# Naming pass over the Vector engine's layer-constant marker tile and the block index passed through the attention step functions

A Trainium2 kernel in raw Bass, reviewed for correctness before it was run.

## The reference

~~~python
import numpy as np
import jax
import jax.numpy as jnp
def _softmax(x, axis=-1):
    return jax.nn.softmax(x, axis=axis)
def _gelu(x):
    return jax.nn.gelu(x, approximate=True)
def _silu(x):
    return jax.nn.silu(x)
def _sigmoid(x):
    return jax.nn.sigmoid(x)
def _layernorm(x, axis=-1, eps=1e-05):
    m = jnp.mean(x, axis=axis, keepdims=True)
    v = jnp.var(x, axis=axis, keepdims=True)
    return (x - m) / jnp.sqrt(v + eps)
def _scatter_add(tgt, idx, src, axis=0):
    return tgt.at[idx].add(src)
def _segment_sum(src, seg, n):
    return jax.ops.segment_sum(src, seg, n)
kernel_name = 'mk_gnn_resnorm_d1_gnn_r8_137008'
def setup_inputs(seed: int=0):
    np.random.seed(seed)
    _w = jnp.asarray
    def _rec_inputs():
        import jax
        import jax.numpy as jnp
        _gk = jax.random.key(seed)
        x = -0.0006008 + 1.001 * jax.random.normal(jax.random.fold_in(_gk, 1), (6250, 128), jnp.float32)
        src = jax.random.randint(jax.random.fold_in(_gk, 2), (100000,), 0, 6250, jnp.int32)
        dst = jax.random.randint(jax.random.fold_in(_gk, 3), (100000,), 0, 6250, jnp.int32)
        _o = jnp.argsort(dst, stable=True)
        src = src[_o]
        dst = dst[_o]
        edge_type_32 = jax.random.randint(jax.random.fold_in(_gk, 12), (100000,), 0, 32, jnp.int32)
        node_type_16 = jax.random.randint(jax.random.fold_in(_gk, 13), (6250,), 0, 16, jnp.int32)
        return (x, src, dst, edge_type_32, node_type_16)
    x, src, dst, edge_type_32, node_type_16 = _rec_inputs()
    def _L0_gnn_setup():
        import jax, jax.numpy as jnp
        import numpy as np
        N = 2500
        E = 40000
        DIN = 128
        HID = 128
        H = 8
        HS = HID // H
        NT = 16
        RT = 32
        L = 2
        OUT = 128
        SQRT_D = float(np.sqrt(HS))
        def typed_linear(x, t, W):
            y_all = jnp.einsum('nd,tdo->nto', x, W)
            return jnp.take_along_axis(y_all, t[:, None, None], axis=1)[:, 0]
        def edge_softmax(a, dst, n):
            amax = jax.ops.segment_max(a, dst, num_segments=n)
            ex = jnp.exp(a - amax[dst])
            s = jax.ops.segment_sum(ex, dst, num_segments=n)
            return ex / s[dst]
        def gt_layer(x, ntype, etype, src, dst, Wk, Wq, Wv, Wa, Watt, Wmsg, pri, skip, g, b):
            n = x.shape[0]
            k = typed_linear(x, ntype, Wk).reshape(n, H, HS)
            q = typed_linear(x, ntype, Wq).reshape(n, H, HS)
            v = typed_linear(x, ntype, Wv).reshape(n, H, HS)
            kT = jnp.einsum('nhd,htdo->nhto', k, Watt)
            vT = jnp.einsum('nhd,htdo->nhto', v, Wmsg)
            kw = kT[src, :, etype]
            m = vT[src, :, etype]
            a = jnp.einsum('ehd,ehd->eh', kw, q[dst]) * pri[:, etype].T / SQRT_D
            att = edge_softmax(a, dst, n)
            msg = (m * att[:, :, None]).reshape(-1, H * HS)
            hag = jax.ops.segment_sum(msg, dst, num_segments=n)
            h = jax.nn.silu(typed_linear(hag, ntype, Wa))
            alpha = jax.nn.sigmoid(skip[ntype])[:, None]
            h = h * alpha + x * (1.0 - alpha)
            mu = jnp.mean(h, axis=-1, keepdims=True)
            var = jnp.mean((h - mu) ** 2, axis=-1, keepdims=True)
            return (h - mu) * jax.lax.rsqrt(var + 1e-05) * g + b
        key = jax.random.key(seed)
        ks = jax.random.split(key, 16)
        f32 = jnp.float32
        return {'x': jax.random.normal(ks[0], (N, DIN), f32), 'ntype': jax.random.randint(ks[1], (N,), 0, NT), 'etype': jax.random.randint(ks[2], (E,), 0, RT), 'src': jax.random.randint(ks[3], (E,), 0, N), 'dst': jax.random.randint(ks[4], (E,), 0, N), 'Wk': jax.random.normal(ks[5], (L, NT, DIN, HID), f32) / np.sqrt(DIN), 'Wq': jax.random.normal(ks[6], (L, NT, DIN, HID), f32) / np.sqrt(DIN), 'Wv': jax.random.normal(ks[7], (L, NT, DIN, HID), f32) / np.sqrt(DIN), 'Wa': jax.random.normal(ks[8], (L, NT, HID, HID), f32) / np.sqrt(HID), 'Watt': jax.random.normal(ks[9], (L, H, RT, HS, HS), f32) / np.sqrt(HS), 'Wmsg': jax.random.normal(ks[10], (L, H, RT, HS, HS), f32) / np.sqrt(HS), 'pri': jnp.ones((L, H, RT), f32), 'skip': jnp.ones((L, NT), f32), 'ln_g': jnp.ones((L, HID), f32), 'ln_b': jnp.zeros((L, HID), f32), 'ff_w': jax.random.normal(ks[11], (HID, OUT), f32) / np.sqrt(HID), 'ff_b': jnp.zeros((OUT,), f32)}
    _L0_gnn_all = _L0_gnn_setup()
    _L0_gnn_in = {k: v for k, v in _L0_gnn_all.items() if k in ('Wk', 'Wq', 'Wv', 'Wa', 'Watt', 'Wmsg', 'pri', 'skip', 'ln_g', 'ln_b', 'ff_w', 'ff_b')}
    del _L0_gnn_all
    return {'x': x, 'src': src, 'dst': dst, 'edge_type_32': edge_type_32, 'node_type_16': node_type_16, 'L0_gnn_Wk': _L0_gnn_in['Wk'], 'L0_gnn_Wq': _L0_gnn_in['Wq'], 'L0_gnn_Wv': _L0_gnn_in['Wv'], 'L0_gnn_Wa': _L0_gnn_in['Wa'], 'L0_gnn_Watt': _L0_gnn_in['Watt'], 'L0_gnn_Wmsg': _L0_gnn_in['Wmsg'], 'L0_gnn_pri': _L0_gnn_in['pri'], 'L0_gnn_skip': _L0_gnn_in['skip'], 'L0_gnn_ln_g': _L0_gnn_in['ln_g'], 'L0_gnn_ln_b': _L0_gnn_in['ln_b'], 'L0_gnn_ff_w': _L0_gnn_in['ff_w'], 'L0_gnn_ff_b': _L0_gnn_in['ff_b']}
def reference(x, src, dst, edge_type_32, node_type_16, L0_gnn_Wk, L0_gnn_Wq, L0_gnn_Wv, L0_gnn_Wa, L0_gnn_Watt, L0_gnn_Wmsg, L0_gnn_pri, L0_gnn_skip, L0_gnn_ln_g, L0_gnn_ln_b, L0_gnn_ff_w, L0_gnn_ff_b):
    import jax
    import jax.numpy as jnp
    def _L0_gnn_ref(x, ntype, etype, src, dst, Wk, Wq, Wv, Wa, Watt, Wmsg, pri, skip, ln_g, ln_b, ff_w, ff_b):
        import jax, jax.numpy as jnp
        import numpy as np
        N = 2500
        E = 40000
        DIN = 128
        HID = 128
        H = 8
        HS = HID // H
        NT = 16
        RT = 32
        L = 2
        OUT = 128
        SQRT_D = float(np.sqrt(HS))
        def typed_linear(x, t, W):
            y_all = jnp.einsum('nd,tdo->nto', x, W)
            return jnp.take_along_axis(y_all, t[:, None, None], axis=1)[:, 0]
        def edge_softmax(a, dst, n):
            amax = jax.ops.segment_max(a, dst, num_segments=n)
            ex = jnp.exp(a - amax[dst])
            s = jax.ops.segment_sum(ex, dst, num_segments=n)
            return ex / s[dst]
        def gt_layer(x, ntype, etype, src, dst, Wk, Wq, Wv, Wa, Watt, Wmsg, pri, skip, g, b):
            n = x.shape[0]
            k = typed_linear(x, ntype, Wk).reshape(n, H, HS)
            q = typed_linear(x, ntype, Wq).reshape(n, H, HS)
            v = typed_linear(x, ntype, Wv).reshape(n, H, HS)
            kT = jnp.einsum('nhd,htdo->nhto', k, Watt)
            vT = jnp.einsum('nhd,htdo->nhto', v, Wmsg)
            kw = kT[src, :, etype]
            m = vT[src, :, etype]
            a = jnp.einsum('ehd,ehd->eh', kw, q[dst]) * pri[:, etype].T / SQRT_D
            att = edge_softmax(a, dst, n)
            msg = (m * att[:, :, None]).reshape(-1, H * HS)
            hag = jax.ops.segment_sum(msg, dst, num_segments=n)
            h = jax.nn.silu(typed_linear(hag, ntype, Wa))
            alpha = jax.nn.sigmoid(skip[ntype])[:, None]
            h = h * alpha + x * (1.0 - alpha)
            mu = jnp.mean(h, axis=-1, keepdims=True)
            var = jnp.mean((h - mu) ** 2, axis=-1, keepdims=True)
            return (h - mu) * jax.lax.rsqrt(var + 1e-05) * g + b
        h = x
        for l in range(L):
            h = gt_layer(h, ntype, etype, src, dst, Wk[l], Wq[l], Wv[l], Wa[l], Watt[l], Wmsg[l], pri[l], skip[l], ln_g[l], ln_b[l])
        return h @ ff_w + ff_b
    x = _layernorm(x + _L0_gnn_ref(x, node_type_16, edge_type_32, src, dst, L0_gnn_Wk, L0_gnn_Wq, L0_gnn_Wv, L0_gnn_Wa, L0_gnn_Watt, L0_gnn_Wmsg, L0_gnn_pri, L0_gnn_skip, L0_gnn_ln_g, L0_gnn_ln_b, L0_gnn_ff_w, L0_gnn_ff_b), axis=-1)
    return x
_drawn_inputs = setup_inputs
def setup_inputs(seed=0):
    import zlib
    import numpy as np
    out = dict(_drawn_inputs(seed))
    spreads = {'L0_gnn_pri': (1.0, 0.2),
     'L0_gnn_skip': (1.0, 0.2),
     'L0_gnn_ln_g': (1.0, 0.2),
     'L0_gnn_ln_b': (0.0, 0.1),
     'L0_gnn_ff_b': (0.0, 0.1)}
    factors = {}
    for name, (base, spread) in spreads.items():
        noise = np.random.default_rng([zlib.crc32(name.encode()), seed]).standard_normal(out[name].shape)
        drawn = base * np.exp(spread * noise) if base else spread * noise
        out[name] = jnp.asarray(drawn.astype(out[name].dtype))
    for name, factor in factors.items():
        out[name] = (out[name] * factor).astype(out[name].dtype)
    return out
~~~

## The kernel before

This version passed the check below.

Parts that the change does not touch are left out, as marked.

~~~python
import numpy as np
import concourse.bass as bass
from concourse import mybir
from contextlib import ExitStack
P = 128
N, E, D, H, HS, RT, NT, L = 6250, 100000, 128, 8, 16, 32, 16, 2
NTILES = -(-N // P)
NPAD = NTILES * P
SORTED_TILES = NTILES - 1 + NT
GROUP = 4
GROUPS = SORTED_TILES // GROUP
EPP = -(-E // P)
ETILES = EPP
EROWS = ETILES + 2
BLOCK = 32
NBLOCKS = -(-(ETILES + NTILES - 1) // BLOCK)
SLOTS = NBLOCKS * BLOCK
SCOLS = -(-SLOTS // P)
CHUNKS = P // H
PER_CHUNK = BLOCK // CHUNKS
CLEN = PER_CHUNK * P
QUAD = 4
QPB = BLOCK // QUAD
NQUADS = NBLOCKS * QPB
FIRST_WEIGHED = 4
FIRST_SUMMED = FIRST_WEIGHED + 1
BIG = 1.0e30
NO_NODE = 8192.0
NO_DST = 20000.0
EPS = 1e-5
X_PART = [0, 0, 0, 1, 1, 1, 2, 2]
W_PART = [0, 1, 2, 0, 1, 2, 0, 1]
PARTS = len(X_PART)
Z_BANK, OUT_BANK = (1, 7), (3, 4)
TABLE_ROW = 2 * D
PREP_COLUMNS = 11264
RHS0 = D - H
SUMC = H + D
def gnn_kernel(nc, x, src, dst, etype, ntype, Wk, Wq, Wv, Wa, Watt, Wmsg, pri, skip, ln_g, ln_b, ff_w, ff_b, out):
    F32, I32, BF16 = mybir.dt.float32, mybir.dt.int32, mybir.dt.bfloat16
    ALU, ACT, AX = mybir.AluOpType, mybir.ActivationFunctionType, mybir.AxisListType
    PE_, DVE_ = mybir.EngineType.PE, mybir.EngineType.DVE
    ctx = ExitStack()
    with ctx:
        def sb(name, shape, dt):
            return ctx.enter_context(nc.sbuf_tensor(name, shape, dt))
        def sem(name):
            return ctx.enter_context(nc.semaphore(name))
        def dram(name, shape, dt):
            return nc.dram_tensor(name, shape, dt).ap()
# ... lines 51 to 94 left out
        rows = region_a[:, :].rearrange("p (r s n) -> p r s n", r=2, s=BLOCK)
        onehots = region_b[:, :].rearrange("p (r s n) -> p r s n", r=2, s=BLOCK)
        stage = region_a[:, :].rearrange("p (r t n) -> p r t n", r=2, t=RT)
        rb16 = region_b[:, :].bitcast(BF16)
        spare = sums[:, :].rearrange("p c n -> p (c n)")
        kvq = spare[:, 0:12 * D].rearrange("p (r n) -> p r n", r=4)
        resid1, resid2 = spare[:, 12 * D:15 * D], spare[:, 15 * D:18 * D]
        rel_f = spare[:, 0:L * 1024].rearrange("p (l n) -> p l n", l=L)
        rel_r = spare[:, 2048:3072]
        rel_p = spare[:, 3072:6144].bitcast(BF16).rearrange("p (l k w n) -> p l k w n", l=L, k=2, w=3)
        rel_pri = spare[:, 6144:6208].rearrange("p (l t) -> p l t", l=L)
        w_rel = rb16[:, 0:8192].rearrange("p (k n) -> p k n", k=2 * H)
        x_spread = rb16[:, 8192:12288].rearrange("p (r k w d) -> p r k w d", r=2, k=2 * H, w=PARTS)
        x_spreadT = rb16[:, 12288:16384].rearrange("p (r k n) -> p r k n", r=2, k=2 * H)
        def take(base, w, shape):
            v = region_a[:, base:base + w]
            return v.rearrange("p (r a b) -> p r a b", r=2, a=shape[0]), base + w
        o = 0
        g_in, o = take(o, 2 * GROUP * D, (GROUP, D))
        g_res, o = take(o, 2 * GROUP * D, (GROUP, D))
        g_x, o = take(o, 2 * GROUP * D, (GROUP, D))
        g_inT, o = take(o, 2 * GROUP * D, (GROUP, D))
        g_th, o = take(o, 2 * GROUP * D, (GROUP, D))
        g_h, o = take(o, 2 * GROUP * D, (GROUP, D))
        tile_is_type = region_a[:, o:o + SORTED_TILES * NT].rearrange("p (i t) -> p i t", t=NT)
        o = PREP_COLUMNS
        g_hn, o = take(o, 2 * GROUP * D, (GROUP, D))
        g_hnT, o = take(o, 2 * GROUP * D, (GROUP, D))
        g_out, o = take(o, 2 * GROUP * 3 * D, (GROUP, 3 * D))
        junk2 = sb("junk2", [1, 1], F32)
        bn_in = sb("bn_in", [P, 2, GROUP, 6], F32)
        mean_var = sb("mean_var", [P, 2, GROUP, 2], F32)
        var_eps = sb("var_eps", [P, 2, 2, GROUP], F32)
        rstd = sb("rstd", [P, 2, 2, GROUP], F32)
        out_mean_var = sb("out_mean_var", [P, 2, GROUP, 2], F32)
        out_shift = sb("out_shift", [P, 2, GROUP], F32)
        block_keys = sb("block_keys", [P, 2, BLOCK], I32)
        onehotT = sb("onehotT", [P, 2, QUAD, P], BF16)
        prod = sb("prod", [P, 2, QUAD, D], F32)
        score = sb("score", [P, 2, BLOCK, H], F32)
        masked = sb("masked", [P, PER_CHUNK, CHUNKS, H], F32)
        flags = sb("flags", [P, 2, 2, CLEN], F32)
        first_seg = sb("first_seg", [P, CLEN], F32)
        last_seg = sb("last_seg", [P, CLEN], F32)
        fwd = sb("fwd", [P, CLEN], F32)
        bwd = sb("bwd", [P, CLEN], F32)
        edge_max = sb("edge_max", [P, CLEN], F32)
        below_max = sb("below_max", [P, BLOCK, H], F32)
        carry_in = sb("carry_in", [1, 2, 2, H, CHUNKS + 1], F32)
        carry_out = sb("carry_out", [1, 2, H, CHUNKS + 1], F32)
        carry_rows = sb("carry_rows", [1, 2, CHUNKS, H], F32)
        chunk_carry = sb("chunk_carry", [P, 2], F32)
        carried = sb("carried", [1, H], F32)
        lower = sb("lower", [1, H], F32)
        cross_hot = sb("cross_hot", [1, P], F32)
        rescale = sb("rescale", [P, H], F32)
        recip = prod[:, :].rearrange("p r s d -> p (r s d)")[:, 0:NTILES * H].rearrange("p (c h) -> p c h", h=H)
        bank = [ctx.enter_context(nc.psum_tensor(f"bank{i}", [P, 512], F32)) for i in range(8)]
        pool_const = sem("pool_const")
# ... lines 154 to 164 left out
        prep_done, nodes_ready = sem("prep_done"), sem("nodes_ready")
        layer_const_in, alpha_exp, layer_const_ready = sem("layer_const_in"), sem("alpha_exp"), sem("layer_const_ready")
        weights_in = sem("weights_in")
        rel_in, rel_split, parts_stored, w_rel_in = sem("rel_in"), sem("rel_split"), sem("parts_stored"), sem("w_rel_in")
# ... lines 169 to 184 left out
        q_psum, prod_ready, score_ready = sem("q_psum"), sem("prod_ready"), sem("score_ready")
        flags_in = [sem(f"flags_in{i}") for i in range(2)]
        masked_ready, masked_T, scans_ready = sem("masked_ready"), sem("masked_T"), sem("scans_ready")
        chunk_rows, carry_ready, carry_T, max_ready, max_T = (sem("chunk_rows"), sem("carry_ready"), sem("carry_T"),
# ... lines 189 to 254 left out
        ALL_FULL = E // EPP
        LAST_EDGES = E - ALL_FULL * EPP
        NFULL = N // NTILES
        LAST_NODES = N - NFULL * NTILES
# ... lines 259 to 265 left out
        def is_block(b):
            return not isinstance(b, int) or 0 <= b < NBLOCKS
        def wait(eng, semaphore, value):
            if not (isinstance(value, int) and value <= 0):
                eng.wait_ge(semaphore, value)
        class Chain:
            def __init__(self, eng, semaphore):
                self.eng, self.semaphore, self.n = eng, semaphore, 0
            def step(self, instruction):
                instruction.then_inc(self.semaphore, 1)
                self.n = self.n + 1
# ... lines 277 to 292 left out
        HALF_GROUPS = GROUPS // 2
        AGG_PARTS = [slice(k * NTILES // 4, (k + 1) * NTILES // 4) for k in range(4)]
        FOURS = NTILES // 4
# ... lines 296 to 300 left out
        def _(sp):
            def load_weights(ph):
                if ph > 0:
                    for half in (slice(0, NT // 2), slice(NT // 2, NT)):
                        sp.dma_start(w_a[:, half, :], Wa[ph - 1, half].rearrange("t d o -> d t o")).then_inc(weights_in, 16)
                    sp.dma_start(row_const[:, 0, :], ln_g[ph - 1:ph, :].to_broadcast([P, D])).then_inc(layer_const_in, 16)
                    sp.dma_start(row_const[:, 1, :], ln_b[ph - 1:ph, :].to_broadcast([P, D])).then_inc(layer_const_in, 16)
                    sp.dma_start(row_const[:, 2, :], ff_b.unsqueeze(0).to_broadcast([P, D])).then_inc(layer_const_in, 16)
                    sp.dma_start(alpha_t[:, :], skip[ph - 1:ph, :].to_broadcast([P, NT])).then_inc(layer_const_in, 16)
                if ph < 2:
                    for k, w in enumerate((Wq, Wk, Wv)):
                        for half in (slice(0, NT // 2), slice(NT // 2, NT)):
                            sp.dma_start(w_qkv[:, half, k * D:(k + 1) * D], w[ph, half].rearrange("t d o -> d t o")).then_inc(weights_in, 16)
                else:
                    sp.dma_start(w_ff, ff_w).then_inc(weights_in, 16)
# ... lines 316 to 418 left out
            def attend(l):
                def load_flags(i, par):
                    for k in range(2):
                        rows_ = flag_rows[k, bass.ds((2 * i + par) * BLOCK, BLOCK), :]
                        source = bc(rows_.rearrange("(j i) e -> j (i e)", i=PER_CHUNK), 1, H)
                        sp.dma_start(flags[:, par, k, :], source).then_inc(flags_in[par], 16)
                def blocks(i):
                    for par in range(2):
                        b = 2 * i + par
                        wait(sp, scans_ready, b + (l * NBLOCKS - 1))
                        load_flags(i, par)
                repeat(sp, NBLOCKS // 2, blocks)
                sp.wait_ge(q_psum, NQUADS * (l + 1))
                load_weights(l + 1)
# ... lines 433 to 443 left out
        def _(pool):
# ... lines 445 to 508 left out
            def build_table(l):
                pool.wait_ge(prep_done, 1)
                def tile(i, k):
# ... lines 512 to 518 left out
                    pool.sem_inc(passed, 1)
                    chain.step(nc.gpsimd.tensor_copy(x_spread[:, par, :, 0:3, :], bc(kv, 2, 3)))
                    chain.wait()
                    chain.step(nc.gpsimd.tensor_tensor(r1, kv, x_spread[:, par, :, 0, :], ALU.subtract))
                    chain.wait()
                    pool.sem_inc(passed, 1)
                    chain.step(nc.gpsimd.tensor_copy(x_spread[:, par, :, 3:6, :], bc(r1, 2, 3)))
                    chain.wait()
                    chain.step(nc.gpsimd.tensor_tensor(r2, r1, x_spread[:, par, :, 3, :], ALU.subtract))
                    chain.wait()
                    pool.sem_inc(passed, 1)
# ... lines 530 to 535 left out
            def attend(l):
                for par in range(2):
                    pool.wait_ge(table_stored[par], 16 * stage_uses(l + 1, 0, par))
                def gather(b, par, q):
# ... lines 540 to 543 left out
                    if q == 0:
                        pool.wait_ge(keys_ready, b + (l * NBLOCKS + 1))
                    pool.sem_inc(passed, 1)
                    for s in range(QUAD):
# ... lines 548 to 550 left out
                for b in range(2):
                    for q in range(QPB):
                        gather(b, b, q)
                with pool.Fori(1, NBLOCKS // 2) as i:
                    for par in range(2):
                        for q in range(QPB):
# ... lines 557 to 563 left out
        def _(act):
# ... lines 565 to 572 left out
            def typed(ph):
# ... lines 574 to 584 left out
                def scale_res(i, par):
                    g = 2 * i + par
                    act.wait_ge(res_in[par], 16 * i + (16 * (ph - 1) * HALF_GROUPS + 16))
                    act.wait_ge(layer_const_ready, ph)
                    for t in range(GROUP):
                        ins = nc.scalar.activation(g_res[:, par, t], g_res[:, par, t], ACT.Copy,
# ... lines 591 to 630 left out
            def build_table(l):
                def tile(i, k):
                    c = 4 * i + k
                    par = k % 2
                    for half in range(2):
                        act.wait_ge(spread_T, 2 * c + (2 * l * NTILES + half + 1))
                        wait(act, table_psum, 16 * c + (16 * l * NTILES - 16))
                        nc.scalar.copy(x_spreadT[:, par, half * H:(half + 1) * H, :],
                                       bank[half][:, :].bitcast(BF16).rearrange("p (k n) -> p k n", k=H)).then_inc(spreadT_ready, 1)
                    wait(act, table_stored[par], 32 * i + 16 * stage_uses(l, 0, k))
                    for n in range(0, 2 * H, 2):
# ... lines 642 to 649 left out
            def attend(l):
                def keys(b, par):
                    nc.scalar.copy(block_keys[:, par, :], key_of[:, bass.ds(b * BLOCK, BLOCK)]).then_inc(keys_ready, 1)
                def mark(b, par, q):
# ... lines 654 to 656 left out
                    for s in range(QUAD):
                        chain.step(nc.scalar.activation(onehots[:, par, q * QUAD + s], iota_free[:, :], ACT.Abs,
                                                        bias=minus_dst[:, bass.ds(b * BLOCK + (q * QUAD + s), 1)]))
                    chain.wait()
# ... lines 661 to 667 left out
                def turned(b, par, q):
# ... lines 669 to 671 left out
                    nc.scalar.copy(onehotT[:, q % 2], bank[0][:, :].rearrange("p (s e) -> p s e", s=QUAD)).then_inc(onehotT_ready, 1)
                def block_of(b, par):
                    for q in range(QPB):
                        if is_block(b):
# ... lines 676 to 682 left out
                        if q == 4 and is_block(b - 1):
                            before = b + (l * NBLOCKS - 1)
                            act.wait_ge(below_ready, before + 1)
                            nc.scalar.activation(rows[:, 1 - par, :, RHS0:D], below_max[:, :, :], ACT.Exp).then_inc(exp_ready, 1)
# ... lines 687 to 696 left out
                for q in range(2):
                    turned(0, 0, q)
                block_of(0, 0)
                start = chain.n
                block_of(1, 1)
                block_of(2, 0)
                per = chain.n - start
                with act.Fori(1, NBLOCKS // 2 - 1) as i:
                    chain.n = i * per + start
                    block_of(2 * i + 1, 1)
                    block_of(2 * i + 2, 0)
                chain.n = start + per * (NBLOCKS // 2 - 1)
                block_of(NBLOCKS - 1, 1)
                block_of(NBLOCKS, 0)
            typed(0)
            for l in range(L):
# ... lines 713 to 716 left out
        def _(pe):
# ... lines 718 to 797 left out
            def build_table(l):
                pe.wait_ge(w_rel_in, 16 * 2 * PARTS * (l + 1))
                def tile(i, j):
                    c = 4 * i + j
                    par = j % 2
                    pe.wait_ge(spread_ready, c + (l * NTILES + 1))
                    for half in range(2):
                        wait(pe, spreadT_ready, 2 * c + (2 * l * NTILES + half - 1))
                        for k in range(H):
                            ins = nc.tensor.transpose(bank[half][:, :].bitcast(BF16)[:, k * P:(k + 1) * P],
                                                      x_spread[:, par, half * H + k].rearrange("p w d -> p (w d)"), identb[:, :])
                        ins.then_inc(spread_T, 1)
                    for k in range(2 * H):
# ... lines 811 to 820 left out
            def attend(l):
# ... lines 822 to 843 left out
                def sum_quad(b, par, q):
                    quad = b * QPB + (l * NQUADS + q)
                    pe.wait_ge(weighted, quad + 1)
                    for pair in range(2):
                        wait(pe, sum_added, 4 * quad + (2 * pair - 2))
                        for s in range(2):
                            slot = q * QUAD + 2 * pair + s
                            ins = nc.tensor.matmul(bank[5 + pair][:, s * SUMC:(s + 1) * SUMC], onehots[:, par, slot],
                                                   rows[:, par, slot, RHS0:TABLE_ROW], start=True, stop=True)
                        ins.then_inc(sum_psum, 1)
                def block_of(b, par):
                    before = b + (l * NBLOCKS - 1)
                    for q in range(QPB):
                        if is_block(b - 1) and q == FIRST_SUMMED:
# ... lines 858 to 902 left out
                fetch_q(0, 0, 0, slot_tiles(0, 0))
                block_of(0, 0)
                block_of(1, 1)
                block_of(2, 0)
                with pe.Fori(1, NBLOCKS // 2 - 1) as i:
                    block_of(2 * i + 1, 1)
                    block_of(2 * i + 2, 0)
                block_of(NBLOCKS - 1, 1)
                block_of(NBLOCKS, 0)
                for q in range(FIRST_SUMMED):
                    sum_quad(*late_quad(NBLOCKS + 1, 1, q, FIRST_SUMMED))
            typed(0)
            for l in range(L):
# ... lines 916 to 919 left out
        def _(dve):
            v = nc.vector
            chain = Chain(dve, dve_chain)
            def link(instruction):
                chain.step(instruction)
                chain.wait()
            def split_relations(l):
# ... lines 927 to 995 left out
            for d in range(NTILES - 1):
                if d >= 2:
                    chain.wait(chain.n - 1)
                chain.step(v.tensor_scalar((junk, junk_b)[d % 2], dst_f, float(P * (d + 1)), None, ALU.is_lt, ALU.add,
                                           accum_out=bounds[:, d:d + 1]))
            chain.wait()
# ... lines 1002 to 1028 left out
            for k in range(2):
                link(v.tensor_tensor(s_a, srow[:, :, 1, :], srow[:, :, 2 + k, :], ALU.not_equal))
                link(v.tensor_tensor(s_flag[:, k], s_a, s_valid, ALU.mult))
            link(v.tensor_tensor(cross_col, s_valid[:, :, 0], s_flag[:, 0, :, 0], ALU.subtract))
            link(v.scalar_tensor_tensor(slot_no, s_loc[:, :, 0], 1.0, cross_col, ALU.add, ALU.mult))
            link(v.tensor_scalar(cross_col, slot_no, -1.0, None, ALU.add))
            link(v.tensor_scalar(s_flag, s_flag, -BIG, None, ALU.mult))
            v.tensor_scalar(s_valid, s_valid, BIG, -BIG, ALU.mult, ALU.add).then_inc(slot_calc, 1)
            for c in range(SCOLS):
                cols = slice(c * P, (c + 1) * P)
                dve.wait_ge(slot_T, c + 1)
                v.tensor_copy(key_of[:, cols], bank[7][:, 0:P])
                v.tensor_scalar(minus_dst[:, cols], bank[7][:, P:2 * P], -1.0, None, ALU.mult)
                v.tensor_copy(invalid[:, cols], bank[7][:, 2 * P:3 * P])
                v.tensor_copy(crossing[:, c * (P // BLOCK):(c + 1) * (P // BLOCK)],
                              bank[7][0:1, 3 * P:4 * P].rearrange("o (b s) -> o b s", s=BLOCK)[:, :, 0])
                v.tensor_copy(dst_tile[:, cols], bank[1][0:1, 0:P]).then_inc(slot_copied, 1)
            dve.wait_ge(slot_copied, SCOLS)
            dve.wait_ge(flags_stored, 32)
            v.memset(junk[:, 0:1], 0.0).then_inc(prep_done, 1)
            def layer_constants(l):
                dve.wait_ge(alpha_exp, l + 1)
                link(v.tensor_scalar(alpha_t[:, :], alpha_t[:, :], 1.0, None, ALU.add))
                v.tensor_tensor(tile_is_type, bc(type_of_tile[:, :], 2, NT), bc(type_no[:, :], 1, SORTED_TILES), ALU.is_equal)
                link(v.reciprocal(alpha_t[:, :], alpha_t[:, :]))
                link(v.tensor_tensor(tile_is_type, tile_is_type, bc(alpha_t[:, :], 1, SORTED_TILES), ALU.mult))
                link(v.tensor_reduce(half_alpha[:, :], tile_is_type, AX.X, ALU.add))
                link(v.tensor_scalar(one_less_alpha[:, :], half_alpha[:, :], -1.0, 1.0, ALU.mult, ALU.add))
                link(v.tensor_scalar(half_alpha[:, :], half_alpha[:, :], 0.5, None, ALU.mult))
                v.memset(junk2[:, :], 0.0).then_inc(layer_const_ready, 1)
            def statistics(par, kind, tiles, mean_var_, ready):
                for t in range(GROUP):
                    chain.step(v.bn_stats(bn_in[:, par, t, :], tiles(t)))
                chain.wait()
                dve.sem_inc(passed, 1)
                for t in range(GROUP):
                    chain.step(v.bn_aggr(mean_var_[:, par, t, :], bn_in[:, par, t, :]))
                chain.wait()
                v.tensor_scalar(var_eps[:, par, kind], mean_var_[:, par, :, 1], EPS, None, ALU.add).then_inc(ready, 1)
            def typed(ph):
                if ph > 0:
                    layer_constants(ph - 1)
                def combine(i, par):
                    g = 2 * i + par
                    z = bank[Z_BANK[par]][:, :].rearrange("p (t d) -> p t d", t=GROUP)
                    hh, res = g_h[:, par], g_res[:, par]
                    wait(dve, hn_ready, g + ((ph - 1) * GROUPS - 1))
                    dve.wait_ge(tanh_done, g + ((ph - 1) * GROUPS + 1))
                    v.scalar_tensor_tensor(hh, g_th[:, par], 1.0, z, ALU.add, ALU.mult).then_inc(z_used, 1)
                    dve.wait_ge(z_used, g + ((ph - 1) * GROUPS + 1))
                    dve.wait_ge(res_scaled, g + ((ph - 1) * GROUPS + 1))
                    for t in range(GROUP):
                        chain.step(v.scalar_tensor_tensor(hh[:, t], hh[:, t], half_alpha[:, bass.ds(g * GROUP + t, 1)], res[:, t],
                                                          ALU.mult, ALU.add))
                    chain.wait()
                    statistics(par, 0, lambda t: hh[:, t], mean_var, var_ready)
                def centre(i, par):
                    g = 2 * i + par
                    hh, hn = g_h[:, par], g_hn[:, par]
                    dve.wait_ge(rstd_ready, g + ((ph - 1) * GROUPS + 1))
                    for t in range(GROUP):
                        chain.step(v.tensor_scalar(hh[:, t], hh[:, t], mean_var[:, par, t, 0:1], rstd[:, par, 0, t:t + 1],
                                                   ALU.subtract, ALU.mult))
                    chain.wait()
# ... lines 1093 to 1147 left out
            def attend(l):
                def multiply(b, par, q):
                    quad = b * QPB + (l * NQUADS + q)
                    dve.wait_ge(rows_in[q], 64 * b + 64 * (l * NBLOCKS + 1))
                    dve.wait_ge(q_psum, quad + 1)
                    v.tensor_tensor(prod[:, q % 2], bank[1 + q % 2][:, :].rearrange("p (s d) -> p s d", s=QUAD),
                                    rows[:, par, q * QUAD:(q + 1) * QUAD, 0:D], ALU.mult).then_inc(prod_ready, 1)
                def head_sums(b, par, q):
                    quad = b * QPB + (l * NQUADS + q)
                    dve.wait_ge(prod_ready, quad + 1)
                    v.tensor_reduce(score[:, par, q * QUAD:(q + 1) * QUAD, :], prod[:, q % 2].rearrange("p s (h o) -> p s h o", h=H),
                                    AX.X, ALU.add).then_inc(score_ready, 1)
                def weigh(b, par, q):
                    part = rows[:, par, q * QUAD:(q + 1) * QUAD, :]
                    msg = part[:, :, D:2 * D].rearrange("p s (h o) -> p s h o", h=H)
                    dve.wait_ge(exp_ready, 2 * b + (2 * l * NBLOCKS + 1))
                    v.tensor_tensor(msg, msg, bc(part[:, :, RHS0:D], 3, HS), ALU.mult).then_inc(weighted, 1)
                def slot_tiles(b, q):
                    _, tiles = nc.values_load_multi_w_load_instructions(
                        dst_tile[0:1, bass.ds(b * BLOCK + q * QUAD, QUAD)], engines=[DVE_], min_val=0,
                        max_val=NTILES - 1, skip_runtime_bounds_check_because="a count of comparisons with 48 tile numbers")
                    return tiles
                def add(b, q, n, tiles):
                    quad = b * QPB + (l * NQUADS + q)
                    dve.wait_ge(sum_psum, 2 * quad + (n // 2 + 1))
                    wait(dve, sum_added, 4 * quad + n)
                    total = sums[:, bass.ds(tiles[n], 1), :].rearrange("p a n -> p (a n)")
                    v.tensor_tensor(total, total, bank[5 + n // 2][:, (n % 2) * SUMC:(n % 2 + 1) * SUMC],
                                    ALU.add).then_inc(sum_added, 1)
                def scale_crossing(b, tiles):
                    dve.wait_ge(rescale_psum, b + (l * NBLOCKS + 1))
                    link(v.tensor_scalar(rescale[:, :], bank[4][:, 0:H], 1.0, None, ALU.add))
                    wait(dve, sum_added, b * BLOCK + l * NQUADS * QUAD)
                    total = sums[:, bass.ds(tiles[0], 1), :].rearrange("p a n -> p (a n)")
                    chain.step(v.tensor_tensor(total[:, 0:H], total[:, 0:H], rescale[:, :], ALU.mult))
                    messages = total[:, H:SUMC].rearrange("p (h o) -> p h o", h=H)
                    link(v.tensor_tensor(messages, messages, bc(rescale[:, :], 2, HS), ALU.mult))
                def find_maxima(b, old, half, q, place):
                    before = b + (l * NBLOCKS - 1)
                    if (q, place) == (0, 0):
                        dve.wait_ge(score_ready, b * QPB + l * NQUADS)
                        v.tensor_tensor(masked[:, :].rearrange("p i j h -> p j i h"), score[:, old].rearrange("p (j i) h -> p j i h", i=PER_CHUNK),
                                        bc(invalid[:, bass.ds(b * BLOCK - BLOCK, BLOCK)].rearrange("p (j i) -> p j i", i=PER_CHUNK), 3, H),
                                        ALU.add).then_inc(masked_ready, 1)
                    if (q, place) == (0, 1):
                        dve.wait_ge(flags_in[old], half * 32 + 32 * (l * NBLOCKS // 2 + 1))
                        chain.step(v.tensor_tensor_scan(first_seg[:, :], flags[:, old, 0, :], flags[:, old, 0, :], 0.0, ALU.min, ALU.min))
                    if (q, place) == (0, 3):
                        chain.step(v.tensor_tensor_scan(last_seg[:, ::-1], flags[:, old, 1, ::-1], flags[:, old, 1, ::-1], 0.0, ALU.min, ALU.min))
                    if (q, place) == (1, 0):
                        dve.wait_ge(masked_T, before + 1)
                        chain.step(v.tensor_tensor_scan(fwd[:, :], flags[:, old, 0, :], bank[3][:, 0:CLEN], -BIG, ALU.add, ALU.max))
                    if (q, place) == (1, 1):
                        chain.wait()
                        v.tensor_tensor_scan(bwd[:, ::-1], flags[:, old, 1, ::-1], fwd[:, ::-1], -BIG, ALU.add, ALU.max).then_inc(scans_ready, 1)
                    if (q, place) == (2, 0):
                        dve.wait_ge(chunk_rows, before + 1)
                        got = bank[4][0:1, :].rearrange("o (k h j) -> o k h j", k=4, h=H)
                        for n in range(2):
                            at = 1 - n
                            chain.step(v.tensor_copy(carry_in[0:1, n, :, :, at:at + CHUNKS], got[:, 2 * n:2 * n + 2]))
                        chain.step(v.tensor_copy(carry_in[0:1, 0, 0, :, 0], carried[:, :]))
                    if (q, place) == (2, 1):
                        row = lambda ap: ap.rearrange("o h j -> o (h j)")
                        chain.wait()
                        chain.step(v.tensor_tensor_scan(row(carry_out[0:1, 0]), row(carry_in[0:1, 0, 1]), row(carry_in[0:1, 0, 0]),
                                                        -BIG, ALU.add, ALU.max))
                        chain.step(v.tensor_tensor_scan(row(carry_out[0:1, 1])[:, ::-1], row(carry_in[0:1, 1, 1])[:, ::-1],
                                                        row(carry_in[0:1, 1, 0])[:, ::-1], -BIG, ALU.add, ALU.max))
                    if (q, place) == (2, 2):
                        chain.wait()
                        chain.step(v.tensor_copy(carry_rows[0:1, 0], carry_out[0:1, 0, :, 0:CHUNKS].rearrange("o h j -> o j h")))
                        v.tensor_copy(carry_rows[0:1, 1], carry_out[0:1, 1, :, 1:CHUNKS + 1].rearrange("o h j -> o j h")
                                      ).then_inc(carry_ready, 1)
                    if (q, place) == (3, 0):
                        dve.wait_ge(carry_T, before + 1)
                        chain.step(v.tensor_copy(chunk_carry[:, :], bank[4][:, 0:2]))
                    if (q, place) == (3, 1):
                        chain.wait()
                        chain.step(v.scalar_tensor_tensor(edge_max[:, :], first_seg[:, :], chunk_carry[:, 0:1], bwd[:, :], ALU.add, ALU.max))
                    if (q, place) == (3, 2):
                        chain.wait()
                        v.scalar_tensor_tensor(edge_max[:, :], last_seg[:, :], chunk_carry[:, 1:2], edge_max[:, :], ALU.add,
                                               ALU.max).then_inc(max_ready, 1)
                    if (q, place) == (4, 0):
                        dve.wait_ge(max_T, before + 1)
                        by_half = lambda ap: ap.rearrange("p (j i) h -> p i j h", i=PER_CHUNK)
                        v.tensor_tensor(by_half(below_max[:, :, :]), masked[:, :],
                                        bank[3][:, 0:CLEN].rearrange("p (i j h) -> p i j h", i=PER_CHUNK, h=H),
                                        ALU.subtract).then_inc(below_ready, 1)
                        chain.step(v.tensor_tensor(lower[:, :], carry_in[0:1, 0, 0, :, 0], bank[3][0:1, 0:H], ALU.subtract))
                        v.tensor_copy(carried[:, :], carry_out[0:1, 0, :, CHUNKS])
                        v.tensor_scalar(cross_hot[:, :], iota_free[0:1, :], crossing[:, bass.ds(b - 1, 1)], None, ALU.is_equal)
                    if (q, place) == (4, 1):
                        chain.wait()
                        v.tensor_scalar(lower[:, :], lower[:, :], 0.0, None, ALU.min).then_inc(lower_ready, 1)
                    if (q, place) == (4, 3):
                        dve.wait_ge(exp_ready, 2 * before + 2)
                        v.tensor_scalar(lower[:, :], lower[:, :], -1.0, None, ALU.add).then_inc(cross_ready, 1)
                def step(b, par, half, q):
                    late, weigh_next = late_quad(b, par, q, FIRST_SUMMED), late_quad(b, par, q, FIRST_WEIGHED)
                    adding, maxima = is_block(late[0]), is_block(b - 1)
                    if adding:
                        tiles = slot_tiles(late[0], late[2])
                    if is_block(b):
                        multiply(b, par, q)
                    if adding and q == FIRST_SUMMED:
                        scale_crossing(b - 1, tiles)
                    weigh_place = 0 if not is_block(b) and q != FIRST_WEIGHED else 3
                    for place in range(4):
                        if place == 0 and weigh_place == 0 and is_block(weigh_next[0]):
                            weigh(*weigh_next)
                        if adding:
                            add(late[0], late[2], place, tiles)
                        if place == 1 and is_block(b):
                            head_sums(b, par, q)
                        if place == 3 and weigh_place == 3 and is_block(weigh_next[0]):
                            weigh(*weigh_next)
                        if maxima:
                            find_maxima(b, 1 - par, half, q, place)
                def block_of(b, par, half):
                    for q in range(QPB):
                        step(b, par, half, q)
                v.memset(carried[:, :], -BIG)
                dve.wait_ge(spread_ready, NTILES * (l + 1))
                if l:
                    dve.wait_ge(agg_stored, 16 * len(AGG_PARTS) * l)
                link(v.memset(sums[:, :, :], 0.0))
                block_of(0, 0, None)
                chain_start = chain.n
                block_of(1, 1, 0)
                block_of(2, 0, 0)
                per = chain.n - chain_start
                with dve.Fori(1, NBLOCKS // 2 - 1) as i:
                    chain.n = i * per + chain_start
                    block_of(2 * i + 1, 1, i)
                    block_of(2 * i + 2, 0, i)
                chain.n = chain_start + per * (NBLOCKS // 2 - 1)
                block_of(NBLOCKS - 1, 1, NBLOCKS // 2 - 1)
                block_of(NBLOCKS, 0, NBLOCKS // 2 - 1)
                for q in range(FIRST_SUMMED):
                    step(NBLOCKS + 1, 1, None, q)
                dve.wait_ge(sum_added, 4 * NQUADS * (l + 1))
                link(v.tensor_scalar(recip, sums[:, :, 0:H], 1e-30, None, ALU.max))
                link(v.reciprocal(recip, recip))
                for part in AGG_PARTS:
                    messages = sums[:, part, H:SUMC].rearrange("p c (h o) -> p c h o", h=H)
                    v.tensor_tensor(messages, messages, bc(recip[:, part], 3, HS), ALU.mult).then_inc(agg_ready, 1)
            typed(0)
            for l in range(L):
                build_table(l)
                attend(l)
                typed(l + 1)
_INS = ["x", "src", "dst", "edge_type_32", "node_type_16", "L0_gnn_Wk", "L0_gnn_Wq", "L0_gnn_Wv", "L0_gnn_Wa", "L0_gnn_Watt",
        "L0_gnn_Wmsg", "L0_gnn_pri", "L0_gnn_skip", "L0_gnn_ln_g", "L0_gnn_ln_b", "L0_gnn_ff_w", "L0_gnn_ff_b"]
def kernel(**inputs):
# ... lines 1304 to 1309 left out
    for name in _INS:
        a = _np.ascontiguousarray(inputs[name])
        arrays[f"in_{name}_dram"] = a
        args.append(nc.dram_tensor(f"in_{name}_dram", a.shape, _mybir.dt.from_np(a.dtype), kind="ExternalInput").ap())
    args.append(nc.dram_tensor("out_dram", (N, D), _mybir.dt.float32, kind="ExternalOutput").ap())
# ... lines 1315 to 1318 left out
~~~

## The change

The change gives clearer names to two things on the Vector engine side of the graph-attention kernel. The one-element tile whose write signals that a layer's constants are ready becomes `step_mark`. The argument that tells the segment-maximum code which pair of 32-slot blocks it works on becomes `pair`, through `block_of`, `step` and `find_maxima`. Buffers, instruction order and semaphore arithmetic are meant to stay as they were.

~~~diff
--- before.py
+++ after.py
@@ -120,9 +120,9 @@
         o = PREP_COLUMNS
         g_hn, o = take(o, 2 * GROUP * D, (GROUP, D))
         g_hnT, o = take(o, 2 * GROUP * D, (GROUP, D))
         g_out, o = take(o, 2 * GROUP * 3 * D, (GROUP, 3 * D))
-        junk2 = sb("junk2", [1, 1], F32)
+        step_mark = sb("step_mark", [1, 1], F32)
         bn_in = sb("bn_in", [P, 2, GROUP, 6], F32)
         mean_var = sb("mean_var", [P, 2, GROUP, 2], F32)
         var_eps = sb("var_eps", [P, 2, 2, GROUP], F32)
         rstd = sb("rstd", [P, 2, 2, GROUP], F32)
@@ -1054,9 +1054,9 @@
                 link(v.tensor_tensor(tile_is_type, tile_is_type, bc(alpha_t[:, :], 1, SORTED_TILES), ALU.mult))
                 link(v.tensor_reduce(half_alpha[:, :], tile_is_type, AX.X, ALU.add))
                 link(v.tensor_scalar(one_less_alpha[:, :], half_alpha[:, :], -1.0, 1.0, ALU.mult, ALU.add))
                 link(v.tensor_scalar(half_alpha[:, :], half_alpha[:, :], 0.5, None, ALU.mult))
-                v.memset(junk2[:, :], 0.0).then_inc(layer_const_ready, 1)
+                v.memset(step_mark[:, :], 0.0).then_inc(layer_const_ready, 1)
             def statistics(par, kind, tiles, mean_var_, ready):
                 for t in range(GROUP):
                     chain.step(v.bn_stats(bn_in[:, par, t, :], tiles(t)))
                 chain.wait()
@@ -1181,17 +1181,17 @@
                     total = sums[:, bass.ds(tiles[0], 1), :].rearrange("p a n -> p (a n)")
                     chain.step(v.tensor_tensor(total[:, 0:H], total[:, 0:H], rescale[:, :], ALU.mult))
                     messages = total[:, H:SUMC].rearrange("p (h o) -> p h o", h=H)
                     link(v.tensor_tensor(messages, messages, bc(rescale[:, :], 2, HS), ALU.mult))
-                def find_maxima(b, old, half, q, place):
+                def find_maxima(b, old, pair, q, place):
                     before = b + (l * NBLOCKS - 1)
                     if (q, place) == (0, 0):
                         dve.wait_ge(score_ready, b * QPB + l * NQUADS)
                         v.tensor_tensor(masked[:, :].rearrange("p i j h -> p j i h"), score[:, old].rearrange("p (j i) h -> p j i h", i=PER_CHUNK),
                                         bc(invalid[:, bass.ds(b * BLOCK - BLOCK, BLOCK)].rearrange("p (j i) -> p j i", i=PER_CHUNK), 3, H),
                                         ALU.add).then_inc(masked_ready, 1)
                     if (q, place) == (0, 1):
-                        dve.wait_ge(flags_in[old], half * 32 + 32 * (l * NBLOCKS // 2 + 1))
+                        dve.wait_ge(flags_in[old], pair * 32 + 32 * (l * NBLOCKS // 2 + 1))
                         chain.step(v.tensor_tensor_scan(first_seg[:, :], flags[:, old, 0, :], flags[:, old, 0, :], 0.0, ALU.min, ALU.min))
                     if (q, place) == (0, 3):
                         chain.step(v.tensor_tensor_scan(last_seg[:, ::-1], flags[:, old, 1, ::-1], flags[:, old, 1, ::-1], 0.0, ALU.min, ALU.min))
                     if (q, place) == (1, 0):
@@ -1243,9 +1243,9 @@
                         v.tensor_scalar(lower[:, :], lower[:, :], 0.0, None, ALU.min).then_inc(lower_ready, 1)
                     if (q, place) == (4, 3):
                         dve.wait_ge(exp_ready, 2 * before + 2)
                         v.tensor_scalar(lower[:, :], lower[:, :], -1.0, None, ALU.add).then_inc(cross_ready, 1)
-                def step(b, par, half, q):
+                def step(b, par, pair, q):
                     late, weigh_next = late_quad(b, par, q, FIRST_SUMMED), late_quad(b, par, q, FIRST_WEIGHED)
                     adding, maxima = is_block(late[0]), is_block(b - 1)
                     if adding:
                         tiles = slot_tiles(late[0], late[2])
@@ -1263,12 +1263,12 @@
                             head_sums(b, par, q)
                         if place == 3 and weigh_place == 3 and is_block(weigh_next[0]):
                             weigh(*weigh_next)
                         if maxima:
-                            find_maxima(b, 1 - par, half, q, place)
-                def block_of(b, par, half):
+                            find_maxima(b, 1 - par, pair, q, place)
+                def block_of(b, par, pair):
                     for q in range(QPB):
-                        step(b, par, half, q)
+                        step(b, par, pair, q)
                 v.memset(carried[:, :], -BIG)
                 dve.wait_ge(spread_ready, NTILES * (l + 1))
                 if l:
                     dve.wait_ge(agg_stored, 16 * len(AGG_PARTS) * l)
~~~

## The check

The check is the build for the chip, then a run in the instruction-level simulator with its race detector on. The run must end, and the outputs must be finite and agree with the reference within bounds. The ways it can end:

A. it passes
B. a data race: two accesses to the same memory (SBUF, PSUM or DRAM) that nothing orders, a PSUM bank conflict among them
C. a semaphore race: a wait that different increments can meet, or an increment or clear that is not ordered with a wait and can change what the wait sees
D. deadlock or hang: instructions wait on each other for ever, whether the build finds the cycle, the simulator stops, or the run times out
E. NaN or inf turns up in an output or on the way
F. wrong values: finite, but they differ from the reference by more than the check allows
G. a read of memory that was never written or still holds another tile's data, or an access out of bounds
H. the build refuses the kernel: no space, an operand or instruction that the hardware rules do not allow, or a check of the builder such as low-precision accumulation
I. the chip stops the program with an error

## The review, before the run

The baseline passed, so the question is whether the edit changes any emitted instruction, address or wait value, or leaves a name unbound.

**Marker tile.** `step_mark = sb("step_mark", [1, 1], F32)` stands where `junk2` stood, between the `g_out` view and `bn_in`, with the same shape and dtype. The sequence of SBUF allocations is the same, so no later tensor should move.
- Its visible writer is `v.memset(step_mark[:, :], 0.0).then_inc(layer_const_ready, 1)`. Nothing shown reads it.
- The memset follows `link(v.tensor_scalar(half_alpha...))`. `link` waits on the chain, so `half_alpha` and `one_less_alpha` have landed before the increment.
- `layer_constants` runs once for each `ph` of 1 and 2, so the semaphore reaches 1 and then 2. `act.wait_ge(layer_const_ready, ph)` asks for exactly those values.
- No visible line declares another tensor called `step_mark`, and the Python functions called `step` do not clash with it.

**Block-pair argument.** `find_maxima` used the old name `half` only in the `flags_in` wait, which now reads `pair * 32 + 32 * (l * NBLOCKS // 2 + 1)`. The lambda `by_half` is a separate name and is untouched. `step` only passes the value on in `find_maxima(b, 1 - par, pair, q, place)`, and `block_of` only passes it to `step`. Every call is positional, so no keyword can be stale. The loops `for half in ...` in the SP, ACT and PE code are local to their own functions. The PE loop `for pair in range(2)` is inside `sum_quad`, another scope.

**Values over the trips.** ETILES is 782 and NTILES is 49, so NBLOCKS = ceil(830/32) = 26 and each layer has 13 block pairs.
- Each `load_flags(i, par)` issues two DMAs of 16, so `flags_in[par]` rises by 32 per pair. The wait is 32·(pair + 13·l + 1), the count after load `pair` of layer `l`.
- Block 0 passes `None`, but `is_block(-1)` is false and `find_maxima` is skipped. The tail `step(NBLOCKS + 1, 1, None, q)` has `b - 1` = 26, also not a block. `None` never meets the multiplication.
- Blocks 1 and 2 pass 0 and consume the flags of blocks 0 and 1. Trip `i` of `Fori(1, 12)` consumes blocks 2i and 2i+1 with pair `i`. Blocks 25 and 26 pass 12 and consume blocks 24 and 25. All agree with the SP side.

**Flags reuse.** SP overwrites a parity after `wait(sp, scans_ready, b + (l * NBLOCKS - 1))`, which means the scans of block b−2 are finished. `bwd` is the last reader of `flags`, it follows `chain.wait()`, and it carries the `scans_ready` increment. This is safe and unchanged.

**PSUM and accumulation.** Banks 3 to 6, the `sum_psum` and `sum_added` counts and the `start=True, stop=True` flags are not edited. The Trainium skill's "PSUM — Partial Sum Buffer" page says engines must be kept apart by bank and quadrant. The orderings that do so in the baseline are the same instructions here.

**Chain counts.** `per = chain.n - chain_start` and the reset inside the loop depend on the number of `chain.step` calls, which does not change.

**Numerics, shapes, initialisation.** No operand, constant, dtype or access pattern changes.

**Least trusted place.** The omitted lines, chiefly the rest of the Vector engine's code (927–995, 1002–1028 and 1093–1147), could still mention `junk2`. That would be an unbound name while the kernel is built. In the visible code `junk2` has only its declaration and one use, and both are renamed. The setup code's own marker is the separate `junk`, as in `v.memset(junk[:, 0:1], 0.0).then_inc(prep_done, 1)`. A missed use is therefore unlikely. A clash of `step_mark` with a tensor declared in lines 51–94 is less likely still.

Chances: A 96%, B 0.5%, C 0.5%, D 0.5%, E 0.2%, F 0.4%, G 0.2%, H 1.5%, I 0.2%.

Forecast: A

## The result

The version passed the check.

## Why

The change is two renames, and in the code shown no instruction, address or wait value moves with them. The version before the change passed the same check. This one passed too.

**The marker tile.** `step_mark = sb("step_mark", [1, 1], F32)` takes `junk2`'s place in the allocation order, with the same shape and dtype. Its one visible use is `v.memset(step_mark[:, :], 0.0).then_inc(layer_const_ready, 1)`. That memset follows a `link(...)` on `half_alpha`, which waits for the chain, so the constants have landed before the increment. `layer_constants` runs for `ph` 1 and 2, giving counts 1 and 2. `act.wait_ge(layer_const_ready, ph)` asks for 1 and 2.

**The block-pair argument.** It does arithmetic in only one place, `dve.wait_ge(flags_in[old], pair * 32 + 32 * (l * NBLOCKS // 2 + 1))`. NBLOCKS is 26, so the target is 32·(pair + 13·l + 1). SP's `load_flags` issues two DMAs of 16 per parity and pair, so that target is exactly the full count after load `pair` of layer `l`.

Blocks 1 and 2 pass 0, loop trip `i` passes `i`, and the last two `block_of` calls pass 12. They consume blocks 0 and 1, blocks 2i and 2i+1, and blocks 24 and 25. The two call sites that pass `None` are at `b` = 0 and `b` = 27. There `is_block(b - 1)` is false, so `find_maxima` is not called.

**Reuse of `flags`.** SP refills a parity after `wait(sp, scans_ready, b + (l * NBLOCKS - 1))`, which means that block b−2's scans are finished. The last reader of `flags` is the `bwd` scan. It comes after `chain.wait()` and carries the `scans_ready` increment itself. At most one pair of DMAs per parity is therefore in flight, and the wait names their full sum, so no partial count can satisfy it.

**Small slips that would have broken it (worked from the code, not run).**
- If the signature of `find_maxima` had been renamed but not the wait, `half` would be unbound there, unless an omitted line binds it. The build would stop.
- If `pair` came out one too low, the wait would ask for no more than the earlier pairs' loads give, which is 0 at the first pair of layer 0. The scans could then read `flags` while a DMA writes it, which is a data race.
- If `pair` came out one too high, the kernel would deadlock on the first use. At block 1 the Vector engine waits at place (0, 1) for `flags_in[0]` to reach 64. Its first `scans_ready` increment comes later in code order, at (1, 1). SP issues the load of block 2, which would bring `flags_in[0]` to 64, only after `scans_ready` reaches 1. The Vector engine would wait for SP, and SP for the Vector engine.

**Not settled.** The pass shows that no omitted line the build executes breaks on the old names. It does not show how much margin the waits have. The result is also not broken down by output or by error size.

## On a chip

The code shown emits the same instructions before and after, so the change adds no new question for a chip; no chip run of either version is shown. On the flags loads, the Trainium skill's "DMA: Bandwidth & Descriptors" page warns that a shared semaphore can pass early when another transfer's increments fill its count, and this code waits for the full sum of the two transfers in flight.

## The review in hindsight

The forecast was right. The deciding step was following the renamed argument to its only arithmetic use: "`find_maxima` used the old name `half` only in the `flags_in` wait". The review then compared that wait with SP's 32 increments per pair at the first blocks, in the loop and at the last blocks, and it closed the two `None` calls through `is_block`.

It also separated names that only look alike: `by_half`, the `half` loops on other engines and the `pair` loop in `sum_quad`. The doubt it kept, a leftover `junk2` in the omitted lines, was a fair one that the printed code could not close. The pass closes it for every line the build executes.

One point was left implicit. The review counted 32 per pair but did not say why two DMAs on one semaphore cannot meet the wait early. The reason follows from its own paragraph on the reuse of `flags`: the next load of that parity is held until the scans are finished.

## What to carry to other kernels

For a change that only renames, list every use of the old and the new name and check scope: parameters, loop variables and nested functions that share the word. Then find where the renamed value enters an address or a wait, and recompute that number at the first call, a general loop trip, the last call and any call that passes `None`. When several DMAs share one semaphore, check that the wait asks for the full sum of every increment issued on it up to the last DMA it needs and that no later DMA on that semaphore can be issued while those are still in flight.
